# A change to a kernel

A Trainium2 kernel in raw Bass. Each change is traced through the code before it is run; then its result is given, and at the end why.

## The inputs

From the reference program:

~~~python
kernel_name = 'mk_gnn_resnorm_d2_gnn_r8_3acd85'
~~~

The reference program's inputs, by name, type and shape:

~~~text
x: float32 [12500, 32]
src: int32 [400000]
dst: int32 [400000]
edge_attr_32: float32 [400000, 32]
L0_gnn_W1: float32 [32, 32]
L0_gnn_att_s1: float32 [2, 16]
L0_gnn_att_d1: float32 [2, 16]
L0_gnn_b1: float32 [32]
L0_gnn_ea1: float32 [1]
L0_gnn_W2: float32 [32, 32]
L0_gnn_att_s2: float32 [2, 16]
L0_gnn_att_d2: float32 [2, 16]
L0_gnn_b2: float32 [32]
L0_gnn_W3: float32 [32, 32]
L0_gnn_att_s3: float32 [1, 32]
L0_gnn_att_d3: float32 [1, 32]
L0_gnn_b3: float32 [32]
L1_gnn_W1: float32 [96, 64]
L1_gnn_b1: float32 [64]
L1_gnn_W2: float32 [64, 32]
L1_gnn_b2: float32 [32]
~~~

## The kernel

This version passes the check below. Parts that the changes do not touch are left out, as marked.

~~~python
import concourse.bass as bass
from concourse import mybir
from contextlib import ExitStack
N_NODES, N_EDGES, F = 12500, 400000, 32
HID = 64
P = 128
NT = 98
NP = P * NT
NQ = 4
L = 512
SQ = 32
W = L // SQ
NB = 4
NI = 196 // NB
NC = 196
# ... lines 16 to 18 left out
TAILS = (352, 320)
NF = NC - len(TAILS)
FULL = NF * NQ * L
assert EP == N_EDGES and NF * L + sum(TAILS) == Q and all(0 < c <= L and c % SQ == 0 for c in TAILS)
ROW = F + 2
OW = F + 4
BIG = float(2 ** 126)
TU = 7
NU = NT // TU
TN = 14
NN = NT // TN
LEAD = L
SAMPLES = NT * 8
BLK = 7
NBLK = NT // BLK
KT = -(-(P * NBLK + SAMPLES) // P)
SLOTS = 14
assert LEAD == L
# ... lines 37 to 42 stand in the diff
def need(eng, sem, value):
    if isinstance(value, int) and value <= 0:
        return
    eng.wait_ge(sem, value)
def build(nc, I, out):
    fp32, bf16, i32 = mybir.dt.float32, mybir.dt.bfloat16, mybir.dt.int32
    ALU, ACT, AX = mybir.AluOpType, mybir.ActivationFunctionType, mybir.AxisListType
    ctx = ExitStack()
    with ctx:
# ... lines 52 to 54 left out
        def sb(name, shape, dt=fp32):
            return ctx.enter_context(nc.sbuf_tensor(name, shape, dt))
        def sem(name):
            return ctx.enter_context(nc.semaphore(name))
        def view(t, offset, dims, parts=P, p0=0):
            row = 1
            for n in t.shape[1:]:
                row *= n
            return bass.AP(tensor=t, offset=offset + p0 * row, ap=[[row, parts]] + dims)
        dstp = I["dst"]
        rrow = dram("rrow", (NC * NQ * L, 1), bf16)
        table = dram("table", (NP, F), fp32)
# ... lines 67 to 71 left out
        state = dram("state", (EP, OW), fp32)
        vmax = dram("vmax", (EP, F), fp32)
        ident = sb("ident", [P, P])
        qsel = sb("qsel", [P, P], bf16)
        nid = sb("nid", [P, NT])
        x_nm = sb("x_nm", [P, NT, F])
        x1_nm = sb("x1_nm", [P, NT, F])
        idx_all = sb("idx_all", [P, NC + NB, W], i32)
        start_nm = sb("start_nm", [P, NT])
        end_nm = sb("end_nm", [P, NT])
        has_nm = sb("has_nm", [P, NT])
        hasb_nm = sb("hasb_nm", [P, NT])
        cross_nm = sb("cross_nm", [P, NT, 3])
        last_nm = sb("last_nm", [P, NT], i32)
        scat_nm = sb("scat_nm", [P, NT], i32)
        tmp_a = sb("tmp_a", [P, NT])
        tmp_b = sb("tmp_b", [P, NT])
        tmp_c = sb("tmp_c", [P, NT])
        tmp_d = sb("tmp_d", [P, NT])
        past = sb("past", [P, NT])
# ... lines 92 to 110 left out
        nodebuf = sb("nodebuf", [P, 2 * TU * L])
        rowbuf = nodebuf[:, :].bitcast(i32).rearrange("p (t l) -> p t l", l=L)
        riota = view(nodebuf, 12 * L, [[1, SAMPLES]])
# ... lines 114 to 119 left out
        miota = sb("miota", [P, P])
# ... lines 121 to 125 left out
        rowidx = sb("rowidx", [P, KT], i32)
        bound = sb("bound", [P, KT, BLK])
        below = sb("below", [P, KT, BLK])
        is_i = sb("is_i", [P, KT, NBLK])
        nid_half = sb("nid_half", [P, NT])
# ... lines 131 to 136 stand in the diff
        r_sb = [sb(f"r_sb{b}", [P, L]) for b in range(2)]
        adf = [sb(f"adf{b}", [P, L]) for b in range(2)]
        u_sb = sb("u_sb", [P, L])
        pc = sb("pc", [P, L])
        mb = [sb(f"mb{b}", [P, L + 1]) for b in range(2)]
        s_b = [sb(f"s_b{b}", [P, L]) for b in range(2)]
        d_b = [sb(f"d_b{b}", [P, L]) for b in range(2)]
        dm_t = sb("dm_t", [P, 2, W, SQ])
        o_sb = [sb(f"o_sb{b}", [P, W, OW]) for b in range(2)]
        gx = g
        xd_in = [sb(f"xd_in{b}", [P, W, HID]) for b in range(2)]
# ... lines 148 to 151 left out
        ends = sb("ends", [P, 3, OW])
# ... lines 153 to 163 left out
        td = sb("td", [P, NT, 2])
        THX0 = NT * OW
        Z0 = THX0 + 2 * TN * HID
        Z1, Z2 = Z0 + TN * F, Z0 + 2 * TN * F
        assert Z2 + TN * F <= 2 * TU * L
        ng = view(nodebuf, 0, [[OW, NT], [1, OW]])
        thx = [view(nodebuf, THX0 + b * TN * HID, [[HID, TN], [1, HID]]) for b in range(2)]
# ... lines 171 to 176 stand in the diff
        sel_p = [view((xd_in + [dm_t])[t // 8], t % 8 * P, [[1, P]]) for t in range(KT)]
        sel_v = [(pc, h_sb[0], h_sb[1], r_sb[0], r_sb[1])[t // 5] for t in range(KT)]
        tdx = g + xd_in + [view(dm_t, 0, [[HID, W], [1, HID]])]
        bank = [ctx.enter_context(nc.psum_tensor(f"bank{k}", [P, 512], fp32)) for k in range(6)]
        xw = ctx.enter_context(nc.psum_tensor("xw", [P, 2, 512], fp32))
        p_r, p_ad, p_as = bank[0:2], bank[2], bank[3]
# ... lines 183 to 188 stand in the diff
            "xload", "x_t", "par0", "wrep", "wnode", "tickp", "samples", "sums", "ticks", "tickt", "aidx",
            "l1", "rowi", "bound", "cntv", "sel", "acc", "start", "wpe", "ticks2", "tickl")}
        q_row = [sem(f"q_row{k}") for k in range(KT)]
        E = {n: sem("e_" + n) for n in (
# ... lines 193 to 198 stand in the diff
            "ends", "dif", "exp", "zmin", "zexp", "var", "std", "xn", "pt", "xt", "pn",
            "tb", "tst0", "tst1", "chain", "headw", "out")}
        n_g = [sem(f"n_g{u}") for u in range(NU)]
        n_s = [sem(f"n_s{u}") for u in range(NN)]
        def tick(eng, which):
            eng.sem_inc(S[which], 1)
        block = ctx.enter_context(nc.Block())
        def chunk_rows(rows, v):
            if type(v) is int and v >= NF:
                return rows[NQ * first(v):NQ * first(v + 1), :].rearrange("(p j) w -> p (j w)", p=P)
            t = rows[0:FULL, :].rearrange("(v p j) w -> v p (j w)", p=P, j=W)
            return t[v, :, :] if isinstance(v, int) else t[bass.ds(v, 1), :, :].rearrange("v p k -> (v p) k")
        def cols(v, k=None):
            v = v if k is None else v * NB + k
            return TAILS[v - NF] if type(v) is int and v >= NF else L
        def before(v, k=None):
            v = v if k is None else v * NB + k
            return cols(v - 1) if type(v) is int and v > NF else L
        def chunk_tile(t, v, w):
            row = 1
            for n in t.shape[1:]:
                row *= n
            return bass.AP(tensor=t, offset=0, ap=[[row, P], [1, cols(v) // SQ * w]])
        def quarters(rows, v):
            if type(v) is int and v >= NF:
                return rows[NQ * first(v):NQ * first(v + 1), :].rearrange("(q l) w -> q (l w)", q=NQ)
            t = rows[0:FULL, :].rearrange("(v q l) w -> v q (l w)", q=NQ, l=L)
            return t[v, :, :] if isinstance(v, int) else t[bass.ds(v, 1), :, :].rearrange("v q k -> (v q) k")
# ... lines 227 to 230 left out
        def _(eng):
# ... lines 232 to 262 left out
            def later_inputs():
                for k in range(8):
                    at = (k // 2) * Q + (k % 2) * HALF * L
                    eng.dma_start(dt_[:, k, :], bass.AP(tensor=dstp.tensor, offset=LEAD + at - 1, ap=[[L, HALF], [1, L + 1]]))\
# ... lines 267 to 286 left out
                eng.dma_start(x_nm[:, :, :].rearrange("p t f -> p (t f)"), I["x"].rearrange("(p t) f -> p (t f)", t=NT)).then_inc(S["xload"], 16)
            def quarters_r(v):
                t = rrow.rearrange("(v q l) w -> v q (l w)", q=NQ, l=L)
                return t[v, :, 0:cols(v)] if isinstance(v, int) else t[bass.ds(v, 1), :, :].rearrange("v q k -> (v q) k")
            def load_r(v, b, s):
                eng.dma_start(r_in[b][:, 0:cols(v)], quarters_r(v)).then_inc(s, 16)
            def load_gat(layer, v, b):
                n = layer * NC + v
                need(eng, E["pad"], n - 1)
                tick(eng, "tickl")
                eng.dma_start(ad[b][:, 0:cols(v), :].rearrange("q e h -> q (e h)"), quarters(aux, v)).then_inc(E[f"ld{b}"], 16)
# ... lines 298 to 300 left out
            def node(step):
                n0 = step * NN
                if step:
                    if step < 4:
                        src = bass.AP(tensor=state.tensor, offset=(NQ * first(NC - 1) + TAILS[-1] - 1) * OW, ap=[[0, P], [TAILS[-1] * OW, 3], [1, OW]])
                        for b in range(2):
                            eng.wait_ge(E[f"st{b}"], done_st(step - 1))
                        eng.dma_start(ends[:, :, :], src).then_inc(D["ends"], 16)
                    else:
                        src = bass.AP(tensor=vmax.tensor, offset=(NQ * first(NC - 1) + TAILS[-1] - 1) * F, ap=[[0, P], [TAILS[-1] * F, 3], [1, F]])
                        for b in range(2):
                            eng.wait_ge(M[f"st{b}"], done_st(0))
                        eng.dma_start(ends[:, :, 0:F], src).then_inc(D["ends"], 16)
                if step == 4:
                    return
                w, w_d, h_tab, d_tab, h_src = (F, 2, table, adtable, th) if step < 3 else (HID, HID, tablex, adx, thx)
                for u in range(NN):
                    need(eng, D["tb"], n0 + u + 1)
                    tick(eng, "tickl")
                    d_src = td[:, u * TN:(u + 1) * TN, :] if step < 3 else tdx[u][:, 0:TN, :]
                    for t, k, src in ((d_tab, w_d, d_src), (h_tab, w, h_src[u % 2][:, :, :])):
                        tv = t.rearrange("(p t) c -> p (t c)", t=NT)
                        eng.dma_start(tv[:, u * k * TN:(u + 1) * k * TN], src.rearrange("p t c -> p (t c)")).then_inc(D[f"tst{u % 2}"], 16)
                if step == 0:
# ... lines 325 to 327 left out
                    for k in range(8):
                        at = (k % 2) * HALF * NQ * L + (k // 2) * L
                        n = min(HALF, NF - (k % 2) * HALF)
                        eng.dma_start(bass.AP(tensor=rrow.tensor, offset=at, ap=[[NQ * L, n], [1, L]]), rbf[0:n, k, :]).then_inc(S["rw"], 16)
                    for v, at, f, l, n in pieces:
                        eng.dma_start(bass.AP(tensor=rrow.tensor, offset=v * NQ * L + at, ap=[[NQ * L, 1], [L, NQ], [1, n]]),
                                      view(rbf, L + l, [[2 * L, NQ], [1, n]], parts=1, p0=f - HALF)).then_inc(S["rw"], 16)
                for u in range(NN):
                    eng.wait_ge(n_s[u], (step + 1) * TN * 16)
                for b in range(2):
                    eng.wait_ge(D[f"tst{b}"], TST[b][step + 1])
# ... lines 339 to 344 stand in the diff
                if layer == 0:
                    eng.wait_ge(S["rw"], 1 + 16 * (8 + len(pieces)))
                load_gat(layer, 0, 0)
                load_gat(layer, 1, 1)
                def steps(v, b):
                    if not isinstance(v, int) or v + 2 < NC:
                        load_gat(layer, v + 2, b)
                def fill_x(i):
                    if layer == 0:
                        w, total = 2112, EL * HID // P
                        assert total // w == NC // 2 - 1
                        eng.dma_start(wide_v[:, i * w:min(total, (i + 1) * w)] if isinstance(i, int) else wide_v[:, bass.ds(i * w, w)],
                                      wide[:, 0:min(w, total - i * w) if isinstance(i, int) else w]).then_inc(S["wide"], 16)
# ... lines 358 to 362 left out
                with eng.Fori(1, NC // 2 - 2) as i:
# ... lines 364 to 367 left out
            def load_mlp(v, b):
                need(eng, M["pre"], v * 2 - 2)
                tick(eng, "tickl")
# ... lines 371 to 373 left out
                eng.dma_start(xe_t[b][:, :], e_[v, :, :] if isinstance(v, int) else e_[bass.ds(v, 1), :, :].rearrange("v p l -> (v p) l"))\
# ... lines 375 to 379 left out
            with eng.Fori(1, NI - 1) as i:
# ... lines 381 to 386 left out
            for u in range(NU):
                eng.wait_ge(D["xn"], 3 * NN + u + 1)
                a, c = u * TU, (u + 1) * TU
                rows_out = out[0:(P - 1) * NT, :].rearrange("(p t) f -> p (t f)", t=NT)
# ... lines 391 to 394 left out
                if a < c:
                    eng.dma_start(out[(P - 1) * NT + a:(P - 1) * NT + c, :].rearrange("(p t) f -> p (t f)", p=1),
# ... lines 397 to 405 left out
        def _(eng):
            eng.memset(ident[:, :], 0.0).then_inc(S["blk"], 1)
            for o, pattern, base, mult in ((riota, [[BLK, SAMPLES]], 0, 0), (kid_last[:, :], [[BLK * P, KT]], BLK - 1, BLK),
                                           (blk_odd[:, :], [[2 * BLK, NBLK]], -1, 2 * BLK * NBLK), (j_half[:, :], [[1, BLK]], 0, 0),
                                           (kid[:, :], [[P, KT]], 0, 1), (miota[:, :], [[1, P]], 0, 0), (nid[:, :], [[1, NT]], 0, NT)):
                last = eng.iota(o, pattern=pattern, base=base, channel_multiplier=mult, allow_small_or_imprecise_dtypes=True)
            last.then_inc(S["const"], 1)
# ... lines 413 to 418 left out
            eng.affine_select(out=ident[:, :], in_=ident[:, :], compare_op=ALU.not_equal, fill=1.0,
# ... lines 420 to 434 left out
            def search():
                for t in range(KT):
                    eng.wait_ge(S["rowi"], t + 1)
                    eng.indirect_dma_start(row_ids[t], None, dst_rows,
                                           bass.IndirectOffsetOnAxis(ap=rowidx[:, t:t + 1], axis=0)).then_inc(q_row[t], 16)
            def gather_nodes(step):
                src, w = (state, OW) if step < 4 else (vmax, F)
                for t in range(NT):
                    eng.indirect_dma_start(ng[:, t, 0:w], None, src[:, :],
                                           bass.IndirectOffsetOnAxis(ap=last_nm[:, t:t + 1], axis=0)).then_inc(n_g[t // TU], 16)
            def scatter_nodes(step):
                for u in range(NN):
                    need(eng, D["tb"], step * NN + u + 1)
                    for t in range(TN):
                        at = u * TN + t
                        o, i_ = (aux, td[:, at, :]) if step < 3 else (auxx, tdx[u][:, t, :])
                        eng.indirect_dma_start(o[:, :], bass.IndirectOffsetOnAxis(ap=scat_nm[:, at:at + 1], axis=0),
# ... lines 452 to 471 left out
            def gather_edges(pass_, n, k, count=W):
                if pass_ == 3:
                    eng.wait_ge(n_s[k], 4 * TN * 16)
                need(eng, S["aidx"], n + 1)
                tick(eng, "tickp")
                for j in range(count):
                    o, t = (g[k][:, j // 2, (j % 2) * F:(j % 2 + 1) * F], table) if pass_ < 3 else (gx[k][:, j, :], tablex)
# ... lines 479 to 489 stand in the diff
            for k in range(NB):
                gather_edges(0, k, k)
            for layer in range(3):
                node(layer)
                gather_pass(layer)
            node(3)
            gather_pass(3)
# ... lines 497 to 502 stand in the diff
        def _(eng):
            eng.wait_ge(S["blk"], 7)
            def products(l):
                eng.matmul(bank[2 + l][:, 0:ROW], w_rep[l][:, :, :].rearrange("o a k -> o (a k)"), w_att[l][:, :],
# ... lines 507 to 510 left out
            for u in range(NN):
# ... lines 512 to 514 left out
                for k in range(4):
                    w = min(4, TN - 4 * k)
                    last = eng.matmul(p_n[u % 2 * 2 + k // 2][:, (k % 2) * 4 * ROW:((k % 2) * 4 + w) * ROW], x_t[u][0:w * F, k, :],
                                      w_node[0][0:w * F, 0:w, :].rearrange("p t c -> p (t c)"), start=True, stop=True)
                last.then_inc(D["pn"], 1)
            for t in range(KT):
                eng.wait_ge(S["sel"], t + 1)
                last = eng.matmul(p_start, sel_p[t], view(sel_v[t], t % 5 * NT, [[1, NT]]), start=(t == 0), stop=(t == KT - 1))
            last.then_inc(S["acc"], 1)
            eng.wait_ge(S["start"], 1)
            eng.matmul(p_next, ident[:, 1:P], start_nm[:, 0:2], start=True, stop=True).then_inc(S["acc"], 1)
# ... lines 526 to 529 left out
            def node(step):
                for u in range(NN):
# ... lines 532 to 535 left out
                    for k in range(4):
                        w = min(4, TN - 4 * k)
                        last = eng.transpose(p_t[0:w * F, k * P:(k + 1) * P],
                                             xn[b][:, 4 * k:4 * k + w, :].rearrange("p t f -> p (t f)"), ident[:, :])
                    last.then_inc(D["pt"], 1)
                    need(eng, D["xt"], m + 1)
                    need(eng, D["tb"], n)
                    for k in range(4):
# ... lines 544 to 548 left out
                            o, r = p_n[k][:, 0:w * 2 * HID], w_x[0:w * F, 0:w, :, :].rearrange("p t k c -> p (t k c)")
                        last = eng.matmul(o, xt[0:w * F, k, :], r, start=True, stop=True)
                    last.then_inc(D["pn"], 1)
            def restart_row(b, c):
                return eng.matmul(p_r[b][:, 0:c], qsel[0:NQ, :], r_in[b][:, 0:c], start=True, stop=True)
# ... lines 554 to 560 stand in the diff
                    need(eng, E["mn"], n - 1)
# ... lines 562 to 567 stand in the diff
                    last.then_inc(E["pad"], 1)
                def source(i, k):
                    v, b = i * NB + k, k % 2
                    n = v + layer * NC
                    need(eng, E["tin"], n + 1)
                    need(eng, E["u"], n)
                    c = cols(i, k)
                    eng.matmul(p_as[:, 0:c], w_as[layer][:, :], h_sb[b][:, 0:c], start=True, stop=True).then_inc(E["pas"], 1)
                front(0, 0)
                front(0, 1)
                source(0, 0)
# ... lines 579 to 590 stand in the diff
                source(NI - 1, NB - 1)
            node(3)
            def front(v, b):
                need(eng, M[f"ld{b}"], (v - b) * 24 + 48)
                need(eng, M["rs"], v - 1)
                tick(eng, "tickt")
                restart_row(b, cols(v)).then_inc(M["pr"], 1)
                for h in range(2):
                    need(eng, M["pre"], v * 2 + (h - 1))
                    eng.matmul(p_hid[h][:, 0:cols(v)], w_hid[:, h, :], xe_t[b][:, 0:cols(v)], start=True, stop=True).then_inc(M["phid"], 1)
            def back(v):
                need(eng, M["scan"], v)
                for h in range(2):
                    need(eng, M["rel"], v * 2 + (h + 1))
                    last = eng.matmul(p_v[:, 0:cols(v)], w_out[:, h, :], hid[h][:, 0:cols(v)], start=(h == 0), stop=(h == 1))
                last.then_inc(M["pv"], 1)
            front(0, 0)
            front(1, 1)
            back(0)
            with eng.Fori(1, NC // 2 - 1) as i:
                for b in range(2):
                    front(i * 2 + b, b)
                    back(i * 2 + (b - 1))
            for b in range(2):
                front(NC - 2 + b, b)
# ... lines 616 to 618 left out
        def _(eng):
            def copy(o, i):
                return eng.activation(o, i, ACT.Copy)
            eng.dma_start(idx_all[:, 0:NB, :], I["src"][:, 0:NB, :]).then_inc(S["src"], 16)
# ... lines 623 to 627 left out
            def take(u):
# ... lines 629 to 631 left out
                for k, w in ((0, 8), (1, TN - 8)):
                    p = p_n[b * 2 + k]
                    copy(th[b][:, 8 * k:8 * k + w, :], view(p, 0, [[ROW, w], [1, F]]))
                    last = copy(td[:, at + 8 * k:at + 8 * k + w, :], view(p, F, [[ROW, w], [1, 2]]))
                last.then_inc(D["tb"], 1)
# ... lines 637 to 642 left out
            eng.wait_ge(S["src"], 16)
            for k in range(NB):
                copy(idx[k][:, :], idx_all[:, k, :]).then_inc(S["aidx"], 1)
# ... lines 646 to 653 left out
            eng.dma_start(idx_all[:, NB:, :], I["src"][:, NB:, :]).then_inc(S["src"], 16)
            eng.wait_ge(S["par"], N_PAR * 16)
            eng.activation(ea_s[:, 1:2], ea_s[:, 0:1], ACT.Tanh).then_inc(S["act0"], 1)
            eng.wait_ge(S["src"], 32)
            def next_idx(v, k):
                src = idx_all[:, v + NB, :] if isinstance(v, int) else idx_all[:, bass.ds(v + NB, 1), :].rearrange("p c k -> p (c k)")
                copy(idx[k][:, :], src).then_inc(S["aidx"], 1)
            def node(step):
                for u in range(NN if step < 4 else NU):
# ... lines 663 to 676 left out
                    if step < 4:
                        need(eng, D["pt"], m + 1)
                        copy(xt[:, 0:3, :], p_t[:, 0:3 * P].rearrange("p (a b) -> p a b", a=3))
                        copy(xt[0:(TN - 12) * F, 3, :], p_t[0:(TN - 12) * F, 3 * P:4 * P]).then_inc(D["xt"], 1)
# ... lines 681 to 683 left out
                        if step < 3:
                            for k, w in ((0, 8), (1, TN - 8)):
                                copy(th[b][:, 8 * k:8 * k + w, :], view(p_n[k], 0, [[ROW, w], [1, F]]))
                                last = copy(td[:, at + 8 * k:at + 8 * k + w, :], view(p_n[k], F, [[ROW, w], [1, 2]]))
                        else:
                            for k in range(4):
                                w = min(4, TN - 4 * k)
                                copy(thx[b][:, 4 * k:4 * k + w, :], view(p_n[k], 0, [[2 * HID, w], [1, HID]]))
                                last = copy(tdx[u][:, 4 * k:4 * k + w, :], view(p_n[k], HID, [[2 * HID, w], [1, HID]]))
                        last.then_inc(D["tb"], 1)
# ... lines 694 to 699 stand in the diff
                    need(eng, E["pr"], n + 1)
                    need(eng, E["mb"], n - 1)
                    c = cols(i, k)
                    copy(r_sb[b][:, 0:c], p_r[b][:, 0:c]).then_inc(E["rs"], 1)
                def refill(i, k):
                    v = i * NB + k
                    need(eng, E["tin"], v + (layer * NC + 1))
                    tick(eng, "ticks")
                    next_idx(v, k)
                def exps(i, k):
                    n = i * NB + (layer * NC + k)
                    need(eng, E["dif"], n + 1)
                    c = cols(i, k)
                    eng.activation(xw[:, 0, 0:c], xw[:, 0, 0:c], ACT.Exp).then_inc(E["exp"], 1)
                    eng.activation(pc[:, 0:c], xw[:, 1, 0:c], ACT.Exp).then_inc(E["exp"], 1)
                def sloped(i, k):
# ... lines 716 to 718 left out
                    c = cols(i, k)
                    eng.activation(u_sb[:, 0:c], xw[:, 0, 0:c], ACT.Copy, scale=slope).then_inc(E["u2"], 1)
                def ends_in(i, k):
# ... lines 722 to 725 left out
                    w = cols(v) // SQ
                    copy(view(o_sb[b], F, [[2, 2], [OW, w], [1, 2]]), view(dm_t, 0, [[W * SQ, 2], [SQ, w], [16, 2]])).then_inc(E["dm"], 1)
                def ends_out(i, k):
# ... lines 729 to 732 left out
                    tick(eng, "ticks")
                    eng.dma_start(chunk_rows(state, v), chunk_tile(o_sb[b], v, OW)).then_inc(E[f"st{b}"], 16)
                slope = 0.01 if layer == 0 else 0.2
                def chunk(i, k):
                    exps(i, k)
                    if layer or type(i) is not int or i * NB + k > 0:
                        refill(i if k + 1 < NB else i + 1, (k + 1) % NB)
                    restart(i if k + 2 < NB else i + 1, (k + 2) % NB)
                    ends_in(i, k)
                    sloped(i if k + 1 < NB else i + 1, (k + 1) % NB)
                    ends_out(i, k)
                if layer == 0:
                    refill(0, 0)
                    refill(0, 1)
                restart(0, 0)
                restart(0, 1)
                if layer:
                    refill(0, 0)
# ... lines 751 to 758 stand in the diff
                    ends_in(NI - 1, k)
                    ends_out(NI - 1, k)
                    refill(NI - 1, k + 1)
                    sloped(NI - 1, k + 1)
                    if k + 2 < NB:
                        restart(NI - 1, k + 2)
                exps(NI - 1, NB - 1)
                ends_in(NI - 1, NB - 1)
                ends_out(NI - 1, NB - 1)
            node(3)
            def rs(v, b):
                need(eng, M["pr"], v + 1)
                need(eng, M["scan"], v - 1)
                copy(r_sb[b][:, 0:cols(v)], p_r[b][:, 0:cols(v)]).then_inc(M["rs"], 1)
            def rel(v):
                for h in range(2):
# ... lines 775 to 777 left out
                    eng.activation(hid[h][:, 0:cols(v)], p_xs[h][:, 0:cols(v)], ACT.Relu, bias=b_hid[:, h:h + 1]).then_inc(M["rel"], 1)
            def store(v, b):
                need(eng, M["out"], v + 1)
                tick(eng, "ticks")
                eng.dma_start(chunk_rows(vmax, v), chunk_tile(o_sb[b], v, F)).then_inc(M[f"st{b}"], 16)
            def mlp(i, k, refill=True):
                v, b = i * NB + k, k % 2
                if not isinstance(v, int) or v + 1 < NC:
# ... lines 786 to 790 left out
                if not isinstance(v, int) or v > 0:
# ... lines 792 to 795 left out
            with eng.Fori(1, NI - 1) as i:
                for k in range(NB):
                    mlp(i, k)
            for k in range(NB):
                mlp(NI - 1, k, refill=False)
# ... lines 801 to 803 left out
        def _(eng):
# ... lines 805 to 810 left out
            for l in range(3):
                last = v_.memset(w_att[l][:, :], 0.0)
            last.then_inc(S["zero"], 1)
            for l in range(3):
                v_.memset(w_node[l][:, :, :], 0.0)
            for t in (w_hid, w_out, w_x):
                last = v_.memset(t[tuple([slice(None)] * len(t.shape))], 0.0)
            last.then_inc(S["zero"], 1)
            v_.memset(eps[:, :], LN_EPS)
            link(v_.memset(end_nm[:, NT - 1:NT], float(EP)))
# ... lines 821 to 829 left out
            def row(t):
# ... lines 831 to 839 left out
            def pairs():
                link(v_.tensor_scalar(pair_row[:, :], row_cnt[:, :], 1.0, -1.0, ALU.max, ALU.add))
                link(v_.tensor_tensor(pair_blk[:, :], kid[:, :], pair_row[:, :], ALU.subtract))
                v_.scalar_tensor_tensor(bound[:, :, :], view(pair_blk, 0, [[1, KT], [0, BLK]]), float(BLK), view(j_half, 0, [[0, KT], [1, BLK]]),
                                        ALU.mult, ALU.add).then_inc(S["bound"], 1)
# ... lines 845 to 854 left out
            def place(t):
                v_.tensor_scalar(sel_p[t], miota[:, :], pair_p[:, t:t + 1], None, ALU.is_equal)
                v_.tensor_tensor(view(sel_v[t], t % 5 * NT, [[BLK, NBLK], [1, BLK]]), view(is_i, t * NBLK, [[1, NBLK], [0, BLK]]),
                                 view(below, t * BLK, [[0, NBLK], [1, BLK]]), ALU.mult).then_inc(S["sel"], 1)
# ... lines 859 to 923 left out
            for q in range(NQ):
                last = v_.memset(same_head[0][q * F:(q + 1) * F, q * F:(q + 1) * F], 1.0)
# ... lines 926 to 931 left out
            for q in range(NQ):
                last = v_.memset(rbf[0:1, 2 * q, 0:1], -BIG)
            last.then_inc(S["rw"], 1)
            eng.wait_ge(S["par"], N_PAR * 16)
            for l in range(3):
                last = v_.tensor_scalar(w_as[l][:, :], same_head[1 if l < 2 else 0][:, :], att_col[l][:, 0:1], None, ALU.mult)
            link(last)
            for l in (1, 2):
                last = weights(l)
            last.then_inc(S["wrep"], 1)
# ... lines 942 to 961 left out
            def lk(ins):
                nchain[0] += 1
                ins.then_inc(D["chain"], 1)
                eng.wait_ge(D["chain"], nchain[0])
# ... lines 966 to 968 left out
            def node_tile(step, u):
# ... lines 970 to 976 left out
                tick(eng, "ticks2")
                flat = lambda t: t[:, :, :, :].rearrange("p a t h -> p a (t h)")
                zt, z2t, et = z[:, 0:T, :], z2[:, 0:T, :], e_sb[:, 0:T, :]
                if step == 4:
                    def crossing(q):
                        return view(ends, q * OW, [[0, T], [1, F]]), view(cross_nm, at * 3 + q, [[3, T], [0, F]])
                    lk(v_.tensor_tensor(et, *crossing(0), ALU.min))
                    for q in (1, 2):
                        lk(v_.tensor_tensor(z2t, *crossing(q), ALU.min))
                        lk(v_.tensor_tensor(et, et, z2t, ALU.max))
                    lk(v_.tensor_tensor(et, et, view(bias2, 0, [[0, T], [1, F]]), ALU.add))
                    lk(v_.tensor_tensor(et, et, view(hasb_nm, at, [[1, T], [0, F]]), ALU.min))
                    lk(v_.tensor_tensor(et, et, x1_nm[:, at:at + T, :], ALU.max))
# ... lines 990 to 993 left out
                if step < 4:
                    lk(v_.tensor_copy(m4[:, 0, :, :], ng[:, at:at + T, F + 2:OW]))
                    cross_b = view(cross_nm, at * 3, [[1, 3], [3, T], [0, 2]])
                    lk(v_.tensor_tensor(m4[:, 1:4, :, :], cross_b, view(ends, F + 2, [[OW, 3], [0, T], [1, 2]]), ALU.min))
                    lk(v_.tensor_reduce(nm[:, :, :].rearrange("p t h -> p (t h)"), view(m4, 0, [[1, 2 * T], [2 * T, 4]]), AX.X, ALU.max))
                    v_.tensor_tensor(flat(m4), flat(m4), view(nm, 0, [[0, 4], [1, 2 * T]]), ALU.subtract).then_inc(D["dif"], 1)
                    need(eng, D["exp"], n - NN + 1)
                    v_.tensor_tensor(d4[:, 0, :, :], w4[:, 0, :, :], ng[:, at:at + T, F:F + 2], ALU.mult)
                    lk(v_.tensor_tensor(d4[:, 1:4, :, :], w4[:, 1:4, :, :], view(ends, F, [[OW, 3], [0, T], [1, 2]]), ALU.mult))
                    lk(v_.tensor_reduce(dn[:, :, :].rearrange("p t h -> p (t h)"), view(d4, 0, [[1, 2 * T], [2 * T, 4]]), AX.X, ALU.add))
                    lk(v_.tensor_scalar(dn[:, :, :], dn[:, :, :], 1e-16, None, ALU.add))
                    lk(v_.reciprocal(dn[:, :, :], dn[:, :, :]))
                    lk(v_.tensor_tensor(dn[:, :, :], dn[:, :, :], view(has_nm, at, [[1, T], [0, 2]]), ALU.mult))
                    lk(v_.tensor_tensor(flat(k4), flat(w4), view(dn, 0, [[0, 4], [1, 2 * T]]), ALU.mult))
# ... lines 1008 to 1011 left out
                    lk(v_.tensor_tensor(by_head(nodebuf, Z0, F), by_head(nodebuf, at * OW, OW), coef(0), ALU.mult))
                    for q in range(3):
                        lk(v_.tensor_tensor(by_head(nodebuf, Z1, F), by_head(ends, q * OW, 0), coef(q + 1), ALU.mult))
                        lk(v_.tensor_tensor(zt, zt, z2t, ALU.add))
                    lk(v_.tensor_tensor(zt, zt, view(bias[step - 1], 0, [[0, T], [1, F]]), ALU.add))
                if step == 1:
                    lk(v_.tensor_scalar(zt, zt, ea_s[:, 3:4], None, ALU.mult))
                    lk(v_.scalar_tensor_tensor(zt, zt, 0.05, zt, ALU.mult, ALU.add))
                if step in (1, 2):
                    v_.tensor_scalar(z2t, zt, 0.0, None, ALU.min).then_inc(D["zmin"], 1)
                    need(eng, D["zexp"], n - NN + 1)
                    lk(v_.scalar_tensor_tensor(zt, zt, 0.0, e_sb, ALU.max, ALU.add))
                    lk(v_.tensor_scalar(zt, zt, -1.0, 3.0, ALU.add, ALU.min))
                    v_.tensor_scalar(xn[b], zt, -3.0, None, ALU.max).then_inc(D["xn"], 1)
                    return
                if step == 4:
                    lk(v_.tensor_tensor(zt, ng[:, at:at + T, 0:F], view(bias2, 0, [[0, T], [1, F]]), ALU.add))
                    lk(v_.tensor_tensor(zt, zt, view(hasb_nm, at, [[1, T], [0, F]]), ALU.min))
                    lk(v_.tensor_tensor(zt, zt, et, ALU.max))
                lk(v_.tensor_tensor(zt, zt, x_in[:, at:at + T, :], ALU.add))
                lk(v_.tensor_reduce(row2[:, 0:T], zt, AX.X, ALU.add))
                lk(v_.scalar_tensor_tensor(zt, view(row2, 0, [[1, T], [0, F]]), -1.0 / F, zt, ALU.mult, ALU.add))
                lk(v_.tensor_tensor(z2t, zt, zt, ALU.mult))
                v_.tensor_reduce(row1[:, 0:T], z2t, AX.X, ALU.add).then_inc(D["var"], 1)
                need(eng, D["std"], (step - 3) * NN + u + 1)
                lk(v_.reciprocal(row2[:, 0:T], std[:, 0:T]))
                if step == 3:
                    lk(v_.tensor_tensor(xn[b], zt, view(row2, 0, [[1, T], [0, F]]), ALU.mult))
                    v_.tensor_copy(x1_nm[:, at:at + T, :], xn[b]).then_inc(D["xn"], 1)
# ... lines 1041 to 1050 stand in the diff
                        eng.wait_ge(e_g[k][h], gathered(layer, i, k, h))
                    c, w = cols(i, k), cols(i, k) // SQ
                    v_.transpose(view(h_sb[b], 0, [[1, w], [w, SQ]]), view(g[k], 0, [[F, w], [1, F]])).then_inc(E["tin"], 1)
                def lead(i, k):
                    b, c, e = k % 2, cols(i, k), before(i, k)
                    n = i * NB + (layer * NC + k)
                    if layer or type(i) is not int or i * NB + k > 1:
                        turn(i, k)
# ... lines 1059 to 1062 left out
                def logits(i, k):
                    b = k % 2
                    c = cols(i, k)
# ... lines 1066 to 1070 left out
                    e = before(i, k)
# ... lines 1072 to 1081 left out
                def sums(i, k):
                    v, b = i * NB + k, k % 2
                    c, w, e = cols(i, k), cols(i, k) // SQ, before(i, k)
                    n = v + layer * NC
                    need(eng, E["exp"], n * 2 + 2)
                    v_.tensor_tensor_scan(d_b[b][:, 0:c], pc[:, 0:c], xw[:, 0, 0:c], d_b[1 - b][:, e - 1:e], ALU.mult, ALU.add).then_inc(E["d"], 1)
                    need(eng, E["d"], n + 1)
                    v_.tensor_tensor(xw[:, 0, 0:c], xw[:, 0, 0:c], h_sb[b][:, 0:c], ALU.mult).then_inc(E["ph"], 1)
                    need(eng, E["ph"], n + 1)
                    v_.tensor_tensor_scan(s_b[b][:, 0:c], pc[:, 0:c], xw[:, 0, 0:c], s_b[1 - b][:, e - 1:e], ALU.mult, ALU.add).then_inc(E["s"], 1)
                    need(eng, E["dm"], n)
                    v_.transpose(dm_t[:, 0, 0:w, :], view(d_b[b], 0, [[1, w], [w, SQ]])).then_inc(E["td"], 1)
                    v_.transpose(dm_t[:, 1, 0:w, :], view(mb[b], 1, [[1, w], [w, SQ]])).then_inc(E["tm"], 1)
# ... lines 1095 to 1113 stand in the diff
                    lead(NI - 1, k + 1)
                logits(NI - 1, NB - 1)
                sums(NI - 1, NB - 1)
            eng.wait_ge(E["ts"], 3 * NC)
            eng.wait_ge(E["tm"], 3 * NC)
            node(3)
            def rows(v, b):
                c, w = cols(v), cols(v) // SQ
                need(eng, M[f"ld{b}"], (v - b) * 24 + 48)
                for h in range(2):
                    need(eng, M["xds"], v * 2 + h)
                    v_.transpose(view(xw, 0, [[1, w], [w, SQ]]), xd_in[b][:, 0:w, h * F:(h + 1) * F]).then_inc(M["txd"], 1)
# ... lines 1126 to 1129 left out
                    v_.tensor_tensor_scan(xds[b][h][:, 0:c], r_sb[b][:, 0:c], p_xd[:, 0:c], xds[1 - b][h][:, before(v) - 1:before(v)], ALU.min, ALU.max).then_inc(M["xds"], 1)
# ... lines 1131 to 1135 left out
            def mlp(i, k, more=True):
                v, b = i * NB + k, k % 2
                c, w = cols(v), cols(v) // SQ
                for h in range(2):
                    eng.wait_ge(e_g[k][h], gathered(3, i, k, h))
                for h in range(2):
                    need(eng, M["rel"], v * 2 + (h - 1))
                    o = view(bank[2], 0, [[1, w], [w, SQ]]) if h == 0 else view(xw, L, [[1, w], [w, SQ]])
# ... lines 1144 to 1151 left out
                v_.tensor_tensor_scan(s_b[b][:, 0:c], r_sb[b][:, 0:c], p_v[:, 0:c], s_b[1 - b][:, before(v) - 1:before(v)], ALU.min, ALU.max).then_inc(M["scan"], 1)
                need(eng, M["scan"], v + 1)
                need(eng, M[f"st{b}"], (v - b) * 8)
                v_.transpose(view(o_sb[b], 0, [[F, w], [1, SQ]]), view(s_b[b], 0, [[1, w], [w, SQ]])).then_inc(M["out"], 1)
# ... lines 1156 to 1158 left out
            with eng.Fori(1, NI - 1) as i:
                for k in range(NB):
                    mlp(i, k)
            for k in range(NB):
                mlp(NI - 1, k, more=k < NB - 1)
            node(4)
_INS = ["x", "src", "dst", "edge_attr_32"] + [f"L0_gnn_{n}{l}" for l in (1, 2, 3) for n in ("W", "att_s", "att_d", "b")] \
# ... lines 1166 to 1210 left out
~~~

## The check

Each version is built for the chip and then run in the instruction-level simulator with its race detector on. The run must end, and the outputs must be finite and agree with the reference within bounds. A version can fail by a data race, a semaphore race, a deadlock, NaN or inf, wrong values, a read of memory that it has not written, or a refusal by the build. The simulator fills memory that was never written with NaN and refuses most reads of bytes that still belong to an earlier tile.

## Change 1, to the kernel above

~~~diff
--- before.py
+++ after.py
@@ -37,6 +37,9 @@
 LAST_P = (N_NODES - (P - 1) * NT)
 LN_EPS = 1e-5
 HALF = NC // 2
+PICKS = 2 * (NI - 2)
+PARTS = 7
+PT = NT // PARTS
 ROUND = float(3 * 2 ** 22)
 def first(v):
     return min(v, NF) * L + sum(TAILS[:max(0, v - NF)])
@@ -131,6 +134,8 @@
         sign_sum = sb("sign_sum", [P, NT])
         idx = [sb(f"idx{k}", [P, W], i32) for k in range(NB)]
         g = [sb(f"g{k}", [P, W, HID]) for k in range(NB)]
+        where_all = sb("where_all", [P, NC, 2])
+        where = [sb(f"where{b}", [P, 2]) for b in range(2)]
         ad = [sb(f"ad{b}", [NQ, L, 2]) for b in range(2)]
         h_sb = [sb(f"h_sb{b}", [P, L]) for b in range(2)]
         r_in = [sb(f"r_in{b}", [NQ, L], bf16) for b in range(2)]
@@ -171,6 +176,11 @@
         z, z2, e_sb = (view(nodebuf, at, [[F, TN], [1, F]]) for at in (Z0, Z1, Z2))
         xn = [view(xe_t[b], 0, [[F, TN], [1, F]]) for b in range(2)]
         xt = view(u_sb, 0, [[P, 4], [1, P]])
+        tab_sb = view(nodebuf, 0, [[F, NT], [1, F]])
+        picked = view(nodebuf, NT * F, [[F, NT], [1, F]])
+        one_p = view(nodebuf, 2 * NT * F, [[1, P]])
+        one_e = view(nodebuf, 2 * NT * F + P, [[1, P]])
+        one_t = view(nodebuf, 2 * NT * F + 2 * P, [[1, NT]])
         spare = s_b + d_b + adf + [u_sb]
         row_ids = [rowbuf[:, t, :] if t < SLOTS else spare[t - SLOTS][:, :].bitcast(i32) for t in range(KT)]
         x_t = [view(g[u // 2], u % 2 * 4 * P, [[P, 4], [1, P]]) for u in range(NN)]
@@ -183,6 +193,8 @@
         p_hid, p_v = (bank[4], bank[5]), bank[3]
         p_xd, p_xs = xw[:, 0, :], (bank[2][:, :], xw[:, 1, :])
         p_t, p_n = bank[0], bank[1:5]
+        p_part = bank[4:6]
+        p_one = bank[4][:, 0:P]
         p_start, p_next = bank[5][:, 0:NT], bank[5][0:P - 1, P:P + 2]
         S = {n: sem("q_" + n) for n in (
             "scat", "const", "zero", "par", "blk", "wide", "fill", "src", "tiles", "dve", "rw", "d0", "act0",
@@ -193,6 +205,7 @@
             "ld0", "ld1", "pr", "rs", "pad", "tin", "adf", "pas", "u", "u2", "lm", "mbc", "mb", "mn", "dif", "exp",
             "d", "ph", "s", "ts", "td", "tm", "dm", "st0", "st1")}
         e_g = [[sem(f"e_g{k}{h}") for h in range(2)] for k in range(NB)]
+        C = {n: sem("c_" + n) for n in ("tab", "all", "where", "one", "turn", "one_e", "part", "mul", "row")}
         M = {n: sem("m_" + n) for n in (
             "ld0", "ld1", "pr", "rs", "txd", "xds", "pre", "txs", "z", "phid", "rel", "pv", "scan", "out", "st0", "st1")}
         D = {n: sem("n_" + n) for n in (
@@ -339,6 +352,8 @@
                 t, o = (adtable, aux) if step < 3 else (adx, auxx)
                 for q in range(NQ):
                     eng.dma_start(o[q * L:q * L + 1, :], t[bass.ds(head[q], 1), :]).then_inc(D["headw"], 16)
+                if step < 3:
+                    eng.dma_start(tab_sb, table.rearrange("(p t) c -> p t c", t=NT)).then_inc(C["tab"], 16)
                 eng.wait_ge(D["headw"], 16 * NQ * (step + 1))
             for layer in range(3):
                 node(layer)
@@ -479,11 +494,15 @@
                     eng.indirect_dma_start(o, None, t[:, :],
                                            bass.IndirectOffsetOnAxis(ap=idx[k][:, j:j + 1], axis=0)).then_inc(e_g[k][j // (W // 2)], 16)
             def gather_pass(pass_):
-                with eng.Fori(1 if pass_ == 0 else 0, NI - 1) as i:
+                few = W - 1 if pass_ < 3 else W
+                for i in range(1 if pass_ == 0 else 0, 2):
                     for k in range(NB):
-                        gather_edges(pass_, i * NB + (pass_ * NC + k), k)
+                        gather_edges(pass_, i * NB + (pass_ * NC + k), k, few if i == 1 and k == 3 else W)
+                with eng.Fori(2, NI - 1) as i:
+                    for k in range(NB):
+                        gather_edges(pass_, i * NB + (pass_ * NC + k), k, few if k % 2 else W)
                 for k in range(NB):
-                    gather_edges(pass_, NC - NB + (pass_ * NC + k), k, cols(NI - 1, k) // SQ)
+                    gather_edges(pass_, NC - NB + (pass_ * NC + k), k, few if k == 1 else cols(NI - 1, k) // SQ)
             search()
             for b in range(2):
                 eng.wait_ge(D[f"tst{b}"], TST[b][1])
@@ -497,6 +516,17 @@
             node(4)
         def gathered(pass_, i, k, h):
             last = min(W // 2, max(0, cols(NI - 1, k) // SQ - h * (W // 2))) * 16
+            if h and k % 2:
+                skipped = NI - 2
+                if pass_ == 3:
+                    before = 3 * ((NI - 1) * (W // 2 * 16) + last - skipped * 16)
+                    return before + (NI - 1) * (W // 2 * 16) + last if type(i) is int and i == NI - 1 else i * (W // 2 * 16) + before + W // 2 * 16
+                before = pass_ * ((NI - 1) * (W // 2 * 16) + last - skipped * 16)
+                if type(i) is int and i == NI - 1:
+                    return before + (NI - 1) * (W // 2 * 16) + last - skipped * 16
+                if type(i) is int and i == 0:
+                    return before + W // 2 * 16
+                return i * ((W // 2 - 1) * 16) + (before + W // 2 * 16 + (16 if k == 1 else 0))
             before = pass_ * ((NI - 1) * (W // 2 * 16) + last)
             return before + (NI - 1) * (W // 2 * 16) + last if type(i) is int and i == NI - 1 else i * (W // 2 * 16) + before + W // 2 * 16
         @block.tensor
@@ -554,7 +584,21 @@
             for layer in range(3):
                 if layer:
                     node(layer)
-                def front(i, k):
+                def turned(i, j):
+                    if type(i) is int and i == 1 and j == 0:
+                        eng.wait_ge(C["tab"], 16 * (layer + 1))
+                    need(eng, C["one"], i * 4 + (layer * (PICKS + 1) + j - 2) * 2 + 2)
+                    need(eng, C["mul"], i * (2 * PARTS) + (layer * PICKS + j - 2) * PARTS)
+                    eng.transpose(p_one, one_p, ident[:, :]).then_inc(C["turn"], 1)
+                def parts(i, j, h):
+                    c = layer * PICKS + j - 2
+                    if h == 0:
+                        need(eng, C["one_e"], i * 2 + (c + 1))
+                    for t in range(0, 6) if h == 0 else range(6, PARTS):
+                        need(eng, C["mul"], i * (2 * PARTS) + (c * PARTS + t - 1))
+                        eng.matmul(p_part[t % 2][:, 0:PT * F], one_e, view(nodebuf, t * PT * F, [[1, PT * F]]), start=True, stop=True)\
+                           .then_inc(C["part"], 1)
+                def front(i, k, pick=False):
                     v, b = i * NB + k, k % 2
                     n = v + layer * NC
                     need(eng, E[f"ld{b}"], (v - b) * 16 + (layer * NC * 16 + 32))
@@ -562,6 +606,8 @@
                     tick(eng, "tickt")
                     c = cols(i, k)
                     restart_row(b, c).then_inc(E["pr"], 1)
+                    if pick:
+                        parts(i if k > 1 else i - 1, 0 if k > 1 else 1, k % 2)
                     need(eng, E["adf"], n)
                     for h in range(2):
                         last = eng.matmul(p_ad[:, 0:c], ad_sel[:, h, :], view(ad[b], h, [[2, c]], parts=NQ), start=(h == 0), stop=(h == 1))
@@ -579,12 +625,20 @@
                 for k in range(2, NB):
                     front(0, k)
                     source(0, k - 1)
-                with eng.Fori(1, NI - 1) as i:
+                for k in range(NB):
+                    front(1, k, k > 1)
+                    source(1 - (k == 0), (k - 1) % NB)
+                    if k % 2:
+                        turned(1, k // 2)
+                with eng.Fori(2, NI - 1) as i:
                     for k in range(NB):
-                        front(i, k)
+                        front(i, k, True)
                         source(i - (k == 0), (k - 1) % NB)
-                front(NI - 1, 0)
+                        if k % 2:
+                            turned(i, k // 2)
+                front(NI - 1, 0, True)
                 source(NI - 2, NB - 1)
+                parts(NI - 2, 1, 1)
                 for k in range(1, NB):
                     source(NI - 1, k - 1)
                     front(NI - 1, k)
@@ -694,6 +748,16 @@
             for layer in range(3):
                 if layer:
                     node(layer)
+                def pick_rows(i, j):
+                    c = layer * (PICKS + 1) + j - 2
+                    v = i * NB + (NB + 1 if j else 3)
+                    need(eng, C["one"], i * 4 + c * 2)
+                    tick(eng, "ticks")
+                    src = where_all[:, v, :] if isinstance(v, int) else where_all[:, bass.ds(v, 1), :].rearrange("p c k -> p (c k)")
+                    copy(where[j][:, :], src).then_inc(C["where"], 1)
+                def pick_turned(i, j):
+                    need(eng, C["turn"], i * 2 + (layer * PICKS + j - 1))
+                    copy(one_e, p_one).then_inc(C["one_e"], 1)
                 def restart(i, k):
                     b = k % 2
                     n = i * NB + (layer * NC + k)
@@ -751,8 +815,15 @@
                 sloped(0, 0)
                 for k in range(NB):
                     chunk(0, k)
+                    if k == 1:
+                        if layer == 0:
+                            eng.wait_ge(C["all"], 1)
+                        pick_rows(1, 0)
                 with eng.Fori(1, NI - 1) as i:
                     for k in range(NB):
+                        if k % 2 == 0:
+                            pick_turned(i, k // 2)
+                            pick_rows(i + k // 2, 1 - k // 2)
                         chunk(i, k)
                 for k in range(NB - 1):
                     exps(NI - 1, k)
@@ -1041,10 +1112,30 @@
                 else:
                     v_.tensor_tensor(x1_nm[:, at:at + T, :], zt, view(row2, 0, [[1, T], [0, F]]), ALU.mult).then_inc(D["xn"], 1)
             per_node()
+            eng.wait_ge(S["src"], 32)
+            row_p, row_t = (view(where_all, h, [[2, NC]]) for h in range(2))
+            lk(v_.tensor_copy(row_t, view(idx_all, W - 1, [[W, NC]])))
+            lk(v_.tensor_scalar(row_p, row_t, 1.0 / NT, 0.5 / NT - 0.5, ALU.mult, ALU.add))
+            lk(v_.tensor_scalar(row_p, row_p, ROUND, None, ALU.add))
+            lk(v_.tensor_scalar(row_p, row_p, -ROUND, None, ALU.add))
+            v_.scalar_tensor_tensor(row_t, row_p, -float(NT), row_t, ALU.mult, ALU.add).then_inc(C["all"], 1)
             for layer in range(3):
                 if layer:
                     node(layer)
                 slope = 0.01 if layer == 0 else 0.2
+                def ones(i, j):
+                    need(eng, C["where"], i * 2 + (layer * (PICKS + 1) + j - 1))
+                    v_.tensor_scalar(one_t, miota[:, 0:NT], where[j][:, 1:2], None, ALU.is_equal).then_inc(C["one"], 1)
+                    v_.tensor_scalar(one_p, miota[:, :], where[j][:, 0:1], None, ALU.is_equal).then_inc(C["one"], 1)
+                def keep(i, j, h):
+                    c = layer * PICKS + j - 2
+                    for t in range(0, 4) if h == 0 else range(4, PARTS):
+                        need(eng, C["part"], i * (2 * PARTS) + (c * PARTS + t + 1))
+                        v_.tensor_tensor(picked[:, t * PT:(t + 1) * PT, :], view(p_part[t % 2], 0, [[F, PT], [1, F]]),
+                                         view(nodebuf, 2 * NT * F + 2 * P + t * PT, [[1, PT], [0, F]]), ALU.mult).then_inc(C["mul"], 1)
+                    if h:
+                        need(eng, C["mul"], i * (2 * PARTS) + (c + 1) * PARTS)
+                        v_.tensor_reduce(g[1 if j else 3][:, W // 2 - 1, F:2 * F], view(nodebuf, NT * F, [[1, F], [F, NT]]), AX.X, ALU.add).then_inc(C["row"], 1)
                 def turn(i, k):
                     b = k % 2
                     for h in range(2):
@@ -1095,19 +1186,25 @@
                     need(eng, E["s"], n + 1)
                     need(eng, E[f"st{b}"], (v - b) * 8 + layer * NC * 8)
                     v_.transpose(view(o_sb[b], 0, [[OW, w], [1, SQ]]), view(s_b[b], 0, [[1, w], [w, SQ]])).then_inc(E["ts"], 1)
-                def chunk(i, k):
+                def chunk(i, k, pick=False):
                     logits(i, k)
+                    if pick:
+                        keep(i, k // 2, k % 2)
                     lead(i if k + 1 < NB else i + 1, (k + 1) % NB)
                     sums(i, k)
+                    if pick and k % 2:
+                        ones(i + k // 2, 1 - k // 2)
+                        need(eng, C["row"], i * 2 + (layer * PICKS + k // 2 - 1))
                 if layer == 0:
                     turn(0, 0)
                     turn(0, 1)
                 lead(0, 0)
                 for k in range(NB):
                     chunk(0, k)
+                ones(1, 0)
                 with eng.Fori(1, NI - 1) as i:
                     for k in range(NB):
-                        chunk(i, k)
+                        chunk(i, k, True)
                 for k in range(NB - 1):
                     logits(NI - 1, k)
                     sums(NI - 1, k)
~~~

### Trace

1. The hunks in order.
 - Constants: `PICKS` = 94, `PARTS` = 7, `PT` = 14.
 - New SBUF: `where_all` (1568 B) and two `where` (8 B each).
 - Views of `nodebuf`, in floats: `tab_sb` 0..3136, `picked` 3136..6272, `one_p` 6272..6400, `one_e` 6400..6528, `one_t` 6528..6626.
 - PSUM: `p_part` is banks 4 and 5; `p_one` lies in bank 4. Nine semaphores `C`.
 - SP: loads `table` into `tab_sb`.
 - Pool: drops gather j=15 for some odd chunks; `gathered` is recounted.
 - PE: `turned`, `parts`. ACT: `pick_rows`, `pick_turned`. DVE: where-table, `ones`, `keep`, a wait on `row`.

2. Which chunks lose column 15? Pool skips k=3 for i=1..47 and k=1 for i=2..48 when `pass_ < 3`, 47 each. `keep(i,0,1)` fills `g[3]` of chunk 4i+3, and `keep(i,1,1)` fills `g[1]` of chunk 4i+5, for i=1..47. The sets agree. Gather j=15 lands at `g[k][:, 7, F:2F]`, and the reduce writes `[:, W // 2 - 1, F:2 * F]`, the same bytes.

3. Counts in `gathered`, h=1.
 - k=1: i=0 and i=1 give 128 each, then 112. After i=2 the true sum is 368; the formula gives 2*112+128+16 = 368. At i=48 it is 256+47*112 = 5520; the formula gives 6144+128-752 = 5520.
 - k=3: after i=1 it is 240; the formula gives 112+128. At the end the last trip adds 2*16 = 32: 128+5264+32 = 5424, and 6144+32-752 = 5424.
 - Pass 3 adds three such totals and then steps by 128. All agree.

4. Arithmetic of the pick. `row_p` is idx/98 + 0.0051 - 0.5, rounded by adding 3*2^22, where the spacing is 1. The fraction stays within ±0.495, so the result is the floor; fp32 error near 127 is about 1e-5. `row_t` becomes the remainder. `one_p[e,p]` is transposed to `one_e[p,e]`, so the matmul gives `tab_sb[row_p[e], t, :]`; the product with `one_t` and the sum over t leave one row. Table row p*98+t matches the `"(p t) c -> p t c"` load. Could padding rows be NaN and poison the sum? `x_nm` is loaded as `(p t)` with t=98, so that input covers whole partitions, and for steps 1 and 2 `xn` is clipped to ±3. Every table row is stored by the `tst` DMAs, so the printed lines show finite rows.

5. Are the where-table reads ordered? DVE waits `S["src"]` 32, which is both idx loads in full, so a partial completion cannot pass. The steps are linked by `lk`, and ACT waits `C["all"]` before the first `pick_rows`. The highest v is 48*4+3 = 195, inside 196.

6. Counts with pick number q = 2i+j-2 in layer 0.
 - `pick_rows` waits `one` >= 2q. `ones` waits `where` >= q+1: (1,0) gives 1, (1,1) gives 2.
 - `turned` waits `one` 2q+2 and `mul` 7q. `pick_turned` waits `turn` q+1.
 - `parts` waits `one_e` q+1 and, for slice t, `mul` 7q+t-1, which is slice t-2, the last user of that bank.
 - `keep` waits `part` 7q+t+1, and before the reduce `mul` 7q+7.
 - Layer 1 starts at 95 `where`, 190 `one`, 94 `turn`, 658 `mul`; for example `turned(1,0)` waits 4+(95-2)*2+2 = 192 = 190+2. The extra `ones(48,0)` is counted.

7. PSUM. Does bank 4 collide between transpose, ACT copy and slices? `turned` waits for all seven products of the previous pick, slice 0 waits for `one_e`, and slice 1 waits `mul` 7q, so bank 5 is free. A slice is 448 fp32, inside 512. The PSUM page of the Trainium skill makes two engines in one bank and quadrant an error; each hand-over here has a semaphore. DVE reads only one PSUM operand.

8. Deadlock, i=1. PE order: front(1,1), source(1,0), turned(1,0); front(1,2) with slices 0..5, source(1,1); front(1,3) with slice 6, source(1,2), turned(1,1).
 - DVE chunk(0,3) ends, then `ones(1,0)` lets turned(1,0) go. ACT copies `one_e` before its chunk(1,0).
 - DVE chunk(1,0): `keep` takes slices 0..3. PE slice 5 needs `mul` 4, just supplied; then source(1,1) serves logits(1,1).
 - DVE chunk(1,1): slices 4 and 5 are ready; PE slice 6 needs `mul` 5, given by slice 4. front(1,2) precedes turned(1,1), so lead(1,2) is not behind `ones(1,1)`.
 - ACT `pick_turned(1,1)` comes after its chunk(1,1), which DVE sums(1,1) needs; nothing DVE needs before `ones(1,1)` lies behind it. `restart` needs `restart_row`, issued ahead of the slices.
 A middle trip repeats this.

9. Last trip. `front(NI - 1, 0, True)` issues slices 0..5 of (47,1); source(47,3) and then `parts(NI - 2, 1, 1)` give slice 6, before source(48,0) that logits(48,0) wants. `keep(47,1,1)` supplies `mul` for slice 6 with slice 4. `ones(48,0)` waits `where` 95, supplied by ACT at i=47, k=2. No cycle.

10. The row written by DVE: turn(i,3) runs in chunk(i,2), after the `row` wait closing chunk(i,1); turn(i+1,1) runs after the one closing chunk(i,3). The 2D write overlaps no gather in flight, since those cover j<15. A later full gather at j=15 waits `aidx`, behind `tin`, hence behind the reduce.

11. Same-engine hazards. The VectorE page says DRAIN alone does not cover read-after-write. `one_t` is read in `keep` after `part`, which follows a PE wait on `one`. `picked` is read after `mul`. `one_e` is rewritten only after `turn`, which follows the old slices on PE, where matmuls complete in order.

12. `nodebuf` lifetimes. In step 0 the load follows the `n_s` waits; scatter addresses come from `scat_nm`, made after the search, so `rowbuf` is finished with. In steps 1 and 2 it follows `tst`, behind `tb` and `xn` of every tile, hence behind the `ng` reads. The next `ng` gathers depend on state being stored, behind DVE's last `part` wait. `e_sb` (6216..6664) crosses the one-hot views, but ACT writes it only in node steps. `rbf`, still draining to `rrow`, is passed to `view` as a tensor handle, so it is no slice of `nodebuf`. What backs `wide`, read throughout layer 0, is left out, as are lines 114 to 119; nothing is claimed of it.

13. Resources: printed semaphores total 142 (34+21+25+8+16+17+14+7), now 151 of the 256 on the core, of which some are reserved. SBUF grows by about 1.6 KB; the whole total cannot be formed.

14. No printed line yields a fault. The riskiest access is the reuse of `nodebuf` by `tab_sb`, closed by the `tst` and `n_s` waits ahead of the load; the hidden backing of `wide` keeps some doubt, as a data race. The forecast is a pass.

Verdict before the run: it passes the check (chance of passing: 82 in 100).

### Result

The version passed the check. It also gave the right result on a Trainium2 chip.

## Why change 1 passed

A near version failed with a data race:

~~~text
RaceCondition: Single-core race (core 0)
WRITE(table) without proper synchronization with prior op READ(table) that updates e_g01 to 160, but this WRITE only waited on e_g01 >= 128. Both are SDMA packets (numbered per (queue, engine) ring, over the whole run, in the order their producers registered them): prior is packet #192 on SWDGE queue 0 (qPoolDynamic) engine 14; current is packets on HWDGE queue of SP (qSPDynamicHW) engines 0,1,2,3,4,5,6,7,8,9,10,11,12,13,14,15 (#89 on engine 0): different DMA queues, and nothing but a waited semaphore orders packets across queues. Remedy: wait the earlier DMA's semaphore before issuing the lat [cut]
[cut]
~~~

From that version to this one (the hunks that bear on the fault; 8 others are left out):

~~~diff
--- before.py
+++ after.py
@@ -177,9 +177,9 @@
         xn = [view(xe_t[b], 0, [[F, TN], [1, F]]) for b in range(2)]
         xt = view(u_sb, 0, [[P, 4], [1, P]])
-        h_tab = view(nodebuf, 0, [[F, NT], [1, F]])
-        picked = [view(nodebuf, NT * OW + b * PT * F, [[F, PT], [1, F]]) for b in range(2)]
-        one_p = view(nodebuf, NT * OW + 2 * PT * F, [[1, P]])
-        one_e = view(nodebuf, NT * OW + 2 * PT * F + P, [[1, P]])
-        one_t = view(nodebuf, NT * OW + 2 * PT * F + 2 * P, [[1, NT]])
+        tab_sb = view(nodebuf, 0, [[F, NT], [1, F]])
+        picked = view(nodebuf, NT * F, [[F, NT], [1, F]])
+        one_p = view(nodebuf, 2 * NT * F, [[1, P]])
+        one_e = view(nodebuf, 2 * NT * F + P, [[1, P]])
+        one_t = view(nodebuf, 2 * NT * F + 2 * P, [[1, NT]])
         spare = s_b + d_b + adf + [u_sb]
         row_ids = [rowbuf[:, t, :] if t < SLOTS else spare[t - SLOTS][:, :].bitcast(i32) for t in range(KT)]
@@ -354,5 +354,5 @@
                     eng.dma_start(o[q * L:q * L + 1, :], t[bass.ds(head[q], 1), :]).then_inc(D["headw"], 16)
                 if step < 3:
-                    eng.dma_start(h_tab, table.rearrange("(p t) c -> p t c", t=NT)).then_inc(C["tab"], 16)
+                    eng.dma_start(tab_sb, table.rearrange("(p t) c -> p t c", t=NT)).then_inc(C["tab"], 16)
                 eng.wait_ge(D["headw"], 16 * NQ * (step + 1))
             for layer in range(3):
~~~

The easiest place to break is the destination name in SP's `node`. That function assigns `w, w_d, h_tab, d_tab, h_src = (F, 2, table, ...)`, so inside it `h_tab` is the DRAM `table`.

The near version named its SBUF view `h_tab` and issued `eng.dma_start(h_tab, table.rearrange(...))`. By Python scoping, a rule from the code, that copies `table` onto itself. It explains how an SP queue issues WRITE(table) against gathers that only read it. `e_g01` at 160 is likely j=9 of chunk i=1, k=0: 128 from i=0, then 16 each for j=8 and j=9. The write was ordered only behind 128. The message and the DMA page agree that only a waited semaphore orders different queues.

Here the view is `tab_sb`, which the printed `node` does not assign. The DMA therefore only reads `table` and fills `nodebuf` 0..3136. PE waits `C["tab"]` at `16 * (layer + 1)` before its first transpose, so the slices read loaded bytes. DVE waits on those slices through `part`, so the next layer's table writes also come after the load.

The trace in hindsight. The forecast was right. Steps 6 to 9 carried it: the pick counts, the bank 4 and 5 hand-overs and the order at i=1 and i=47 recount correctly, as do 5520 and 5424 in step 3 and 142 to 151 in step 13. 

Steps 1, 4 and 12 take the load into `tab_sb` as given. None checks that its name escapes the local assignments in `node`, which is what the near run shows to matter, so the real risk was closed only in effect. Step 12 rests on an inference about `rbf` and leaves `wide` open. The simulator pass settles that doubt for the checker, and the separate chip run gave the right result.

To carry over. When a change adds a view in an outer scope and uses it inside a nested function, look for an assignment to the same name in that function, and resolve each DMA's destination to its actual buffer before checking its waits.
